# A change to a kernel

A Trainium2 kernel in raw Bass. Each change is traced through the code before it is run; then its result is given, and at the end why.

## The inputs

From the reference program:

~~~python
kernel_name = 'mk_gnn_resnorm_d2_gnn_r8_608ab7'
~~~

The reference program's inputs, by name, type and shape:

~~~text
x: float32 [1250, 512]
src: int32 [21250]
dst: int32 [21250]
edge_attr_128: float32 [21250, 128]
edge_attr_4: float32 [21250, 4]
edge_attr_8: float32 [21250, 8]
L0_gnn_W_up0: float32 [128, 128]
L0_gnn_W_up1: float32 [128, 128]
L0_gnn_W_mlp1: float32 [8, 64]
L0_gnn_W_mlp2: float32 [64, 64]
L0_gnn_W_mlp3: float32 [64, 64]
L0_gnn_W_mlp4: float32 [64, 512]
L0_gnn_W_out0: float32 [256, 128]
L0_gnn_W_out1: float32 [256, 128]
L1_gnn_We: float32 [3, 128, 512]
L1_gnn_be: float32 [3, 512]
L1_gnn_eps: float32 [3]
L1_gnn_W1: float32 [3, 512, 512]
L1_gnn_b1: float32 [3, 512]
L1_gnn_W2: float32 [3, 512, 512]
L1_gnn_b2: float32 [3, 512]
L1_gnn_gamma: float32 [3, 512]
L1_gnn_beta: float32 [3, 512]
L1_gnn_Wf: float32 [512, 512]
L1_gnn_bf: float32 [512]
~~~

## The kernel

This version passes the check below. Parts that the changes do not touch are left out, as marked.

~~~python
from contextlib import ExitStack
import concourse.bass as bass
from concourse import mybir
ALU = mybir.AluOpType
ACT = mybir.ActivationFunctionType
AX_X = mybir.AxisListType.X
F32 = mybir.dt.float32
F32R = mybir.dt.float32r
BF16 = mybir.dt.bfloat16
I32 = mybir.dt.int32
P = 128
QT = 4
RT = 3
QE = QT * P
SILU_2MOM = 1.679177
AVG_NEIGHBORS = 10.0
LN_EPS = 1e-5
RANGE_WORDS = 4
def build(nc, x, x_planes, src_t, dst_t, ea_t, ya, ef_t, W_up0, W_up1, W_m1, W_m2, W_m3, W_m4, W_out0, W_out1,
          We, We_next, be, be_next, eps, W1, b1, W2, b2, gamma, beta, Wf, bf, out):
    N, D = out.shape
    NT = x.shape[0] // P
    NP = NT * P
    ET = src_t.shape[1]
    NQ = ET // QT
    L = We.shape[0]
    MUL = W_up0.shape[0]
    HID = W_m2.shape[0]
    RB = W_m1.shape[0]
    FC = D // P
    PAIRS = NT // 2
    LAST_ROWS = N - (NT - 1) * P
    assert MUL == P and D == 512 and NT % 2 == 0 and 2 * HID == P and ea_t.shape[0] == P
    table_up = nc.dram_tensor("table_up", (NP, D), F32, kind="Internal").ap()
    table_h = nc.dram_tensor("table_h", (NP, D), F32, kind="Internal").ap()
    ea_parts = nc.dram_tensor("ea_parts", (ET, P, 2 * P), F32, kind="Internal").ap()
    with ExitStack() as ctx:
        def sb(name, shape, dt=F32):
            return ctx.enter_context(nc.sbuf_tensor(name, shape, dt))
        def sem(name):
            return ctx.enter_context(nc.semaphore(name))
        bank = [ctx.enter_context(nc.psum_tensor(f"bank{k}", [P, 512], F32)) for k in range(8)]
# ... lines 43 to 54 left out
        sums = sb("sums", [P, NT, 2 * D])
        idx = sb("idx", [P, QT], I32)
        gat = sb("gat", [P, QT, D])
        pre = sb("pre", [P, QT, D])
        e_parts = sb("e_parts", [P, QT, 2, D], F32R)
# ... lines 60 to 102 left out
        def carve(n):
            taken[0] += n
            return scratch[:, taken[0] - n:taken[0]]
# ... lines 106 to 115 left out
        s_blk, s_wb = sem("blocks_zeroed"), sem("block_weights_loaded")
        s_iota, s_const = sem("iota_made"), sem("consts_made")
        s_ind, s_cnt = sem("indicators_made"), sem("counts_made")
        s_d = sem("dve_chain")
# ... lines 120 to 127 left out
        s_tpw = sem("tpw_multiplied")
        s_g0 = [sem(f"first_gathered{j}") for j in range(QT)]
        s_idx0 = sem("first_idx_copied")
        s_msg, s_w2s, s_p2, s_dot = sem("messages_made"), sem("w2s_made"), sem("p2_made"), sem("dot_chain")
# ... lines 132 to 144 left out
        s_ea = [sem(f"ea_loaded{j}") for j in range(QT)]
        s_g1 = [sem(f"gathered{j}") for j in range(QT)]
        s_idx1 = sem("idx_copied")
        s_a, s_add, s_hi, s_lo, s_full = (sem("edge_multiplied"), sem("pre_made"), sem("e_hi_made"), sem("e_lo_made"),
# ... lines 149 to 161 left out
        block = ctx.enter_context(nc.Block())
        def node_range(eng, row, words):
            low = [0, 1, -L * NT * NQ, 0]
            high = [L * NT * NQ, L * NT * NQ, NQ, ET]
            return [eng.value_load(ranges[0:1, bass.ds(row * RANGE_WORDS + k, 1)], min_val=low[k], max_val=high[k])
                    for k in range(words)]
        def quad_of(step, off):
            return nc.s_assert_within(step + off, 0, NQ - 1,
                                      skip_runtime_bounds_check_because="the ranges are made of quads 0 .. NQ-1")
        def row_block(buffer, t, left):
            return buffer[:, bass.ds(t, 1), left:left + D].rearrange("p a n -> p (a n)")
        def rows_of(table, t):
            return table[bass.ds(t * P, P), :]
        @block.sync
        def _(sp):
# ... lines 177 to 192 left out
                sp.dma_start(wm2[g * HID:(g + 1) * HID, g * HID:(g + 1) * HID], W_m2).then_inc(s_wb, 16)
                sp.dma_start(wm3[g * HID:(g + 1) * HID, g * HID:(g + 1) * HID], W_m3).then_inc(s_wb, 16)
            sp.wait_ge(s_rng, 1)
            with sp.Fori(0, PAIRS) as i:
                for b in range(2):
                    start, end, off = node_range(sp, i * 2 + b, 3)
                    with sp.Fori(start, end) as step:
                        sp.wait_ge(s_mlp, step * 3 + 1)
                        sp.nop(nofuse=True)
                        sp.dma_start(ef_sb[:], ef_t[:, bass.ds(quad_of(step, off) * (QE // 2), QE // 2)]).then_inc(s_ef, 16)
                        sp.wait_ge(s_es_lo, step + 1)
                        sp.nop(nofuse=True)
                        sp.dma_start(ea_raw[:], ea_t[:, bass.ds(quad_of(step, off) * QE, QE)]).then_inc(s_er, 16)
            last_end = sp.value_load(ranges[0:1, (NT - 1) * RANGE_WORDS + 1:(NT - 1) * RANGE_WORDS + 2],
                                     min_val=1, max_val=L * NT * NQ)
            sp.wait_ge(s_mlp, last_end * 3 + 1)
            sp.nop(nofuse=True)
            sp.dma_start(ef_sb[:], ef_t[:, 0:QE // 2]).then_inc(s_ef, 16)
            with sp.Fori(0, PAIRS) as i:
                for b in range(2):
                    t = i * 2 + b
                    sp.wait_ge(s_h0, t + 1)
                    sp.nop(nofuse=True)
                    sp.dma_start(x_in[:, b, :], rows_of(x, t)).then_inc(s_x[b], 16)
                for b in range(2):
                    t = i * 2 + b
                    sp.wait_ge(s_rows0, t + 1)
                    sp.nop(nofuse=True)
                    sp.dma_start(rows_of(table_h, t), sums[:, bass.ds(t, 1), 0:D].rearrange("p a n -> p (a n)")).then_inc(s_tbl, 16)
            sp.wait_ge(s_esw, last_end * 16 + 16)
            sp.nop(nofuse=True)
            with sp.Fori(0, L) as l:
                with sp.Fori(0, PAIRS) as i:
                    for b in range(2):
                        start, end, off = node_range(sp, l * NT + i * 2 + b, 3)
                        with sp.Fori(start, end) as step:
                            for j in range(QT):
                                sp.wait_ge(s_a, (step + l) * QT + j + 1)
                                sp.nop(nofuse=True)
                                sp.dma_start(ea_slot[:, j, :].bitcast(F32), ea_parts[bass.ds(quad_of(step, off) * QT + j, 1), :, :]
                                             .rearrange("t p n -> p (t n)")).then_inc(s_ea[j], 16)
                done = sp.value_load(ranges[0:1, bass.ds((l * NT + NT - 1) * RANGE_WORDS + 1, 1)],
                                     min_val=1, max_val=L * NT * NQ)
                for j in range(QT):
                    sp.wait_ge(s_a, (done + l) * QT + j + 1)
                    sp.nop(nofuse=True)
                    sp.dma_start(ea_slot[:, j, :].bitcast(F32), ea_parts[j, :, :]).then_inc(s_ea[j], 16)
                sp.wait_ge(s_wsp, l * 2 + 2)
                sp.nop(nofuse=True)
                sp.dma_start(we_raw[:], We_next[bass.ds(l, 1), :, :].rearrange("a k n -> k (a n)")).then_inc(s_we, 16)
                with sp.Fori(0, NT) as t:
                    sp.wait_ge(s_rows, l * NT + t + 2)
                    sp.nop(nofuse=True)
                    sp.dma_start(rows_of(table_h, t), sums[:, bass.ds(t, 1), D:2 * D].rearrange("p a n -> p (a n)")).then_inc(s_tbl, 16)
            sp.dma_start(w1_sb[:], Wf.rearrange("(c p) n -> p c n", p=P)).then_inc(s_wf, 16)
            sp.dma_start(b1_bc[:], bf.partition_broadcast(P)).then_inc(s_wf, 16)
            with sp.Fori(0, NT - 1) as t:
                sp.wait_ge(s_frows, t + 3)
                sp.nop(nofuse=True)
                sp.dma_start(rows_of(out, t), sums[:, bass.ds(t, 1), 0:D].rearrange("p a n -> p (a n)")).then_inc(s_out, 16)
            sp.wait_ge(s_frows, NT + 2)
            sp.dma_start(out[(NT - 1) * P:N, :], sums[0:LAST_ROWS, NT - 1, 0:D]).then_inc(s_out, 16)
            sp.wait_ge(s_out, 16 * NT)
            sp.wait_ge(s_up_w, 32)
            sp.wait_ge(s_tbl, 16 * NT * (L + 1))
        @block.gpsimd
        def _(pool):
            nc.gpsimd.iota(iota_int, [[1, NP]], base=0, channel_multiplier=0).then_inc(s_iota, 1)
            nc.gpsimd.iota(q_int, [[0, NT], [1, NQ]], base=1, channel_multiplier=0).then_inc(s_iota, 1)
            nc.gpsimd.memset(ones[:], 1.0).then_inc(s_const, 1)
            nc.gpsimd.memset(zeros[:], 0.0).then_inc(s_const, 1)
            nc.gpsimd.memset(minus_half[:], -0.5).then_inc(s_const, 1)
            pool.wait_ge(s_const, 3)
            nc.gpsimd.affine_select(out=ident[:], in_=ones[:], compare_op=ALU.is_equal, fill=0.0, base=0,
                                    pattern=[[-1, P]], channel_multiplier=1).then_inc(s_const, 1)
            def gather_quad(table, column, count, freed, copied, landed):
                for j in range(0, QT, 2):
                    pool.wait_ge(freed, count * QT + j + 2)
                    nc.gpsimd.tensor_copy(idx[:, j:j + 2], src_idx[:, bass.ds(column + j, 2)]).then_inc(copied, 1)
                    pool.wait_ge(copied, count * (QT // 2) + j // 2 + 1)
                    pool.nop(nofuse=True)
                    for k in range(j, j + 2):
                        pool.indirect_dma_start(out=gat[:, k, :], out_offset=None, in_=table,
                                                in_offset=bass.IndirectOffsetOnAxis(ap=idx[:, k:k + 1], axis=0)
                                                ).then_inc(landed[k], 16)
            nc.gpsimd.memset(msg[:], 0.0).then_inc(s_msg, QT)
            nc.gpsimd.memset(e_full[:], 0.0).then_inc(s_full, 1)
            nc.gpsimd.memset(e_parts[:].rearrange("p a c n -> p (a c n)").bitcast(F32), 0.0).then_inc(s_mlo, QT)
            pool.wait_ge(s_rng, 1)
            pool.wait_ge(s_src, 16)
            pool.wait_ge(s_up_w, 32)
            with pool.Fori(0, PAIRS) as i:
                for b in range(2):
                    start, end, off = node_range(pool, i * 2 + b, 3)
                    with pool.Fori(start, end) as step:
                        gather_quad(table_up, quad_of(step, off) * QT, step, s_msg, s_idx0, s_g0)
            with pool.Fori(0, PAIRS) as i:
                for b in range(2):
                    pool.wait_ge(s_ln0, i * 2 + b + 1)
                    nc.gpsimd.tensor_tensor(rstd[:, b:b + 1], var_eps[:, b:b + 1], minus_half[:], ALU.pow).then_inc(s_rs0, 1)
            with pool.Fori(0, L) as l:
                pool.wait_ge(s_tbl, (l + 1) * (16 * NT))
                pool.nop(nofuse=True)
                with pool.Fori(0, PAIRS) as i:
                    for b in range(2):
                        start, end, off = node_range(pool, l * NT + i * 2 + b, 3)
                        with pool.Fori(start, end) as step:
                            gather_quad(table_h, quad_of(step, off) * QT, step, s_add, s_idx1, s_g1)
                with pool.Fori(0, PAIRS) as i:
                    for b in range(2):
                        pool.wait_ge(s_var, l * NT + i * 2 + b + 1)
                        nc.gpsimd.tensor_tensor(rstd[:, b:b + 1], var_eps[:, b:b + 1], minus_half[:], ALU.pow).then_inc(s_rs, 1)
            with pool.Fori(0, PAIRS) as i:
                for b in range(2):
                    pool.wait_ge(s_fvar, i * 2 + b + 3)
                    nc.gpsimd.tensor_tensor(rstd[:, b:b + 1], var_eps[:, b:b + 1], minus_half[:], ALU.pow).then_inc(s_frs, 1)
        @block.tensor
        def _(pe):
            def up_project(t):
                if t >= 4:
                    pe.wait_ge(s_up_ev, t - 3)
                for c in range(4):
                    last = nc.tensor.matmul(bank[4 + t % 4][:, c * P:(c + 1) * P], x_all[:, c, t * P:(t + 1) * P],
                                            wup[:, min(c, 1), :], start=True, stop=True)
                last.then_inc(s_up_mm, 1)
            pe.wait_ge(s_wu, 32)
            pe.wait_ge(s_xt[0], 16)
            for t in range(NT // 2):
                up_project(t)
            pe.wait_ge(s_ind, NT)
            pe.wait_ge(s_const, 4)
            for k in range(4):
                w = NT * ET // 4
                nc.tensor.matmul(bank[k][0:1, 0:w], ones[:, 0:1], ind_flat[:, k * w:(k + 1) * w],
                                 start=True, stop=True).then_inc(s_cnt, 1)
            pe.wait_ge(s_xt[1], 16)
            for t in range(NT // 2, NT):
                up_project(t)
            pe.wait_ge(s_w0, 16 * 6)
            def mlp(layer, at):
                if layer == 0:
                    pe.wait_ge(s_ef, at * 16 + 16)
                pe.wait_ge(s_silu, at * 3 + 3 + layer)
                w = (wm1, wm2, wm3)[layer]
                rhs = ef_sb[:] if layer == 0 else mlp_h[:, layer - 1, :]
                nc.tensor.matmul(bank[2 + layer % 2][:, 0:QE // 2], w[:], rhs, start=True, stop=True).then_inc(s_mlp, 1)
            def path_weights(step, j):
                g, half = j // 2, j % 2
                if j == 0:
                    pe.wait_ge(s_silu, step * 3 + 6)
                pe.wait_ge(s_msg, step * QT + j + 3)
                nc.tensor.matmul(bank[j % 2][:, :], mlp_h[g * HID:(g + 1) * HID, 2, half * P:(half + 1) * P],
                                 wm4[g * HID:(g + 1) * HID, :], start=True, stop=True).then_inc(s_tpw, 1)
            def visit_first(b, j, one_hots):
                h = one_hots[:, j, :]
                nc.tensor.matmul(bank[4 + 2 * b][:, :], h.bitcast(F32), msg[:, j, 0:D], start=False, stop=False)
                nc.tensor.matmul(bank[5 + 2 * b][:, :], h, e_parts[:, j, 1, :], start=False, stop=False)
                nc.tensor.matmul(bank[5 + 2 * b][:, :], h, e_parts[:, j, 0, :], start=False, stop=False).then_inc(s_b0, 1)
            def own_visit_first(b, j, step):
                pe.wait_ge(s_hot0, step * QT + j + 1)
                pe.wait_ge(s_mlo, step * QT + j + 1 + QT)
                visit_first(b, j, hot)
            def open_sums(banks):
                for k in banks:
                    nc.tensor.matmul(bank[k][:, :], zeros[:, 0:P], zeros[:, :], start=True, stop=False)
            def close_sums(banks, done):
                for k in banks:
                    last = nc.tensor.matmul(bank[k][:, :], zeros[:, 0:P], zeros[:, :], start=False, stop=True)
                last.then_inc(done, 1)
            pe.wait_ge(s_wb, 16 * 6)
# ... lines 363 to 368 left out
            with pe.Fori(0, PAIRS) as i:
                for b in range(2):
                    t = i * 2 + b
                    start, end = node_range(pe, t, 2)
                    pe.wait_ge(s_acc0, t + 1)
                    open_sums((4 + 2 * b, 5 + 2 * b))
# ... lines 375 to 391 left out
            def transpose_sums(t, b):
                pe.wait_ge(s_mi_a, t + 1)
                pe.wait_ge(s_mi_d, t + 1)
                for c in range(8):
                    last = nc.tensor.transpose(bank[2 * b + c // 4][:, (c % 4) * P:(c % 4 + 1) * P],
                                               m_in[:, b, c * P:(c + 1) * P], ident[:])
                last.then_inc(s_mtr, 1)
            def project(t, b):
                pe.wait_ge(s_mt_a, t + 1)
                pe.wait_ge(s_mt_d, t + 1)
                pe.wait_ge(s_h0, t + 1)
                pairs = [(0, 0, wo0, 0), (0, 1, wo0, 1)]
                for m in range(3):
                    pairs += [(1 + m, 2 + m, wo1, 0), (1 + m, 5 + m, wo1, 1)]
                for o, c, w, half in pairs:
                    last = nc.tensor.matmul(bank[4 + b][:, o * P:(o + 1) * P], m_t[:, b, c * P:(c + 1) * P],
                                            w[:, half, :], start=(half == 0), stop=(half == 1))
                last.then_inc(s_prj, 1)
# ... lines 410 to 416 left out
            for b in range(2):
                project(NT - 2 + b, b)
            def edge_products(at, count, j):
                pe.wait_ge(s_ea[j], count * 16 + 16)
                pe.wait_ge(s_add, at * QT + j + 1)
                for k, (a, w) in enumerate(((1, we_hi), (0, we_lo), (0, we_hi))):
                    last = nc.tensor.matmul(bank[j][:, :], ea_slot[:, j, a * P:(a + 1) * P], w[:],
                                            start=(k == 0), stop=(k == 2))
                last.then_inc(s_a, 1)
            def visit(b, j, step, one_hots):
                h = one_hots[:, j, :]
                if j < RT:
                    pe.wait_ge(s_lo, step * RT + j + 1)
                    nc.tensor.matmul(bank[4 + b][:, :], h, e_parts[:, j, 1, :], start=False, stop=False)
                    last = nc.tensor.matmul(bank[4 + b][:, :], h, e_parts[:, j, 0, :], start=False, stop=False)
                else:
                    pe.wait_ge(s_full, step + 1)
                    last = nc.tensor.matmul(bank[4 + b][:, :], h.bitcast(F32), e_full[:], start=False, stop=False)
                last.then_inc(s_b1, 1)
            def transposes(dst_bank, source, done):
                for c in range(FC):
                    last = nc.tensor.transpose(bank[dst_bank][:, c * P:(c + 1) * P], source[:, c * P:(c + 1) * P], ident[:])
                last.then_inc(done, 1)
            def dense(dst_bank, source_t, w, done):
                for c in range(FC):
                    last = nc.tensor.matmul(bank[dst_bank][:, :], source_t[:, c * P:(c + 1) * P], w[:, c, :],
                                            start=(c == 0), stop=(c == FC - 1))
                last.then_inc(done, 1)
            pe.wait_ge(s_h0, NT + 2)
            with pe.Fori(0, L) as l:
                pe.wait_ge(s_wsp, l * 2 + 2)
                pe.nop(nofuse=True)
                first_step = node_range(pe, l * NT, 1)[0]
                for j in range(QT):
                    edge_products(first_step, first_step + l, j)
                with pe.Fori(0, PAIRS) as i:
                    for b in range(2):
                        t = l * NT + i * 2 + b
                        start, end = node_range(pe, t, 2)
                        pe.wait_ge(s_acc1, t + 1)
                        open_sums((4 + b,))
# ... lines 458 to 466 left out
                pe.wait_ge(s_lw, l * (16 * 7) + 16 * 7)
                pe.nop(nofuse=True)
                def transpose_g(n, b):
                    pe.wait_ge(s_gi, n + 1)
                    transposes(b, g_in[:, b, :], s_gtr)
                def times_w1(n, b):
                    pe.wait_ge(s_gt, n + 1)
                    dense(2 + b, g_t[:, b, :], w1_sb, s_z1)
                def transpose_z(n, b):
                    pe.wait_ge(s_zi, n + 1)
                    transposes(4 + b, z_in[:, b, :], s_ztr)
                def times_w2(n, b):
                    pe.wait_ge(s_zt, n + 1)
                    pe.wait_ge(s_yb, n + 1)
                    dense(6 + b, z_t[:, b, :], w2_sb, s_z2)
# ... lines 482 to 497 left out
            def transpose_f(t, b):
                pe.wait_ge(s_fi, t + 1)
                transposes(b, g_in[:, b, :], s_ftr)
            def times_wf(t, b):
                pe.wait_ge(s_ft, t + 1)
                pe.wait_ge(s_fvar, t + 1)
                dense(2 + b, g_t[:, b, :], w1_sb, s_fm)
# ... lines 505 to 514 left out
        def _(act):
# ... lines 516 to 527 left out
            def silu(layer, at):
                act.wait_ge(s_mlp, at * 3 + 4 + layer)
                if layer == 2:
                    act.wait_ge(s_tpw, at * QT + QT)
                scale = float(RB) ** -0.5 if layer == 0 else SILU_2MOM * float(HID) ** -0.5
                nc.scalar.activation(mlp_h[:, layer, :], bank[2 + layer % 2][:, 0:QE // 2], ACT.Silu,
                                     scale=scale).then_inc(s_silu, 1)
            for layer in range(3):
                silu(layer, 0)
            with act.Fori(0, PAIRS) as i:
                for b in range(2):
                    t = i * 2 + b
                    start, end, off = node_range(act, t, 3)
                    with act.Fori(start, end) as step:
                        for j in range(QT):
                            act.wait_ge(s_w2s, step * QT + j + 1)
                            act.wait_ge(s_b0, (step + t) * QT + j + 1 + 2 * QT)
                            for m in range(3):
                                last = nc.scalar.mul(msg[:, j, (2 + m) * P:(3 + m) * P], w2s[:, j, :],
                                                     y_attr[:, bass.ds(quad_of(step, off) * QT + j, 1), 1 + m:2 + m]
                                                     .rearrange("p a c -> p (a c)"))
                            last.then_inc(s_p2, 1)
# ... lines 550 to 559 left out
                        act.wait_ge(s_es_lo, step + 2)
                        act.nop(nofuse=True)
                        act.dma_start(ea_parts[bass.ds(quad_of(step, off) * QT, QT), :, :].rearrange("t p n -> p t n"),
                                      ea_split.bitcast(F32).rearrange("p (t n) -> p t n", t=QT)).then_inc(s_esw, 16)
                    act.wait_ge(s_closed0, t + 1)
                    for c in range(2):
                        last = nc.scalar.copy(sums[:, bass.ds(t, 1), c * D:(c + 1) * D].rearrange("p a n -> p (a n)"),
                                              bank[4 + 2 * b + c][:, :])
                    last.then_inc(s_acc0, 1)
            def copy_sums(t, b):
                act.wait_ge(s_mtr, t + 1)
                nc.scalar.copy(m_in[:, b, 0:D], sums[:, bass.ds(t, 1), 0:D].rearrange("p a n -> p (a n)")).then_inc(s_mi_a, 1)
            def save_sums_t(t, b):
                act.wait_ge(s_mtr, t + 3)
                act.wait_ge(s_prj, t + 1)
                nc.scalar.copy(m_t[:, b, 0:D], bank[2 * b][:, :]).then_inc(s_mt_a, 1)
            def keep_first(t, b):
                act.wait_ge(s_h0, t + 3)
                nc.scalar.copy(h_first[:, bass.ds(t, 1), :], h_now[:, bass.ds(t, 1), :]).then_inc(s_h0c, 1)
            act.wait_ge(s_acc0, NT + 2)
            copy_sums(0, 0)
# ... lines 581 to 592 left out
            with act.Fori(0, L) as l:
                act.wait_ge(s_rows, l * NT + 1)
                act.nop(nofuse=True)
                act.dma_start(w1_sb[:], W1[bass.ds(l, 1), :, :].rearrange("a (c p) n -> p (a c) n", p=P)).then_inc(s_lw, 16)
                act.dma_start(w2_sb[:], W2[bass.ds(l, 1), :, :].rearrange("a (c p) n -> p (a c) n", p=P)).then_inc(s_lw, 16)
                for tile, rows in ((b1_bc, b1), (b2_bc, b2), (gamma_bc, gamma), (beta_bc, beta), (be_bc, be_next)):
                    act.dma_start(tile[:], rows[bass.ds(l, 1), :].rearrange("a n -> (a n)").partition_broadcast(P)).then_inc(s_lw, 16)
                with act.Fori(0, PAIRS) as i:
                    for b in range(2):
                        t = l * NT + i * 2 + b
                        start, end = node_range(act, t, 2)
                        with act.Fori(start, end) as step:
                            for j in range(QT):
# ... lines 606 to 611 left out
                        act.wait_ge(s_closed1, t + 1)
                        nc.scalar.copy(sums[:, bass.ds(i * 2 + b, 1), 0:D].rearrange("p a n -> p (a n)"),
                                       bank[4 + b][:, :]).then_inc(s_acc1, 1)
                def save_g_t(n, b):
                    act.wait_ge(s_gtr, n + 3)
                    act.wait_ge(s_z1, n + 1)
                    nc.scalar.copy(g_t[:, b, :], bank[b][:, :]).then_inc(s_gt, 1)
                def save_z_t(n, b):
                    act.wait_ge(s_ztr, n + 3)
                    act.wait_ge(s_z2, n + 1)
                    nc.scalar.activation(z_t[:, b, :], bank[4 + b][:, :], ACT.Relu).then_inc(s_zt, 1)
                def relu_y(n, b):
                    act.wait_ge(s_yb, n + 3)
                    nc.scalar.activation(y_buf[:, b, :], y_buf[:, b, :], ACT.Relu).then_inc(s_yr, 1)
# ... lines 626 to 636 left out
            def copy_f(t, b):
                act.wait_ge(s_rows, t + ((L - 1) * NT + 2))
                act.wait_ge(s_ftr, t + 1)
                nc.scalar.copy(g_in[:, b, :], h_now[:, bass.ds(t, 1), :].rearrange("p a n -> p (a n)")).then_inc(s_fi, 1)
            def save_f_t(t, b):
                act.wait_ge(s_ftr, t + 3)
                act.wait_ge(s_fm, t + 1)
                nc.scalar.copy(g_t[:, b, :], bank[b][:, :]).then_inc(s_ft, 1)
# ... lines 645 to 654 left out
        def _(dve):
            chain = [0]
            def link(ins):
                chain[0] += 1
                ins.then_inc(s_d, 1)
                dve.wait_ge(s_d, chain[0])
            V = nc.vector
# ... lines 662 to 671 left out
            link(V.tensor_copy(dst_f[:], dst_int[:]))
            link(V.tensor_scalar(tile_int, dst_int[:, 0:ET], P.bit_length() - 1, None, ALU.arith_shift_right))
            link(V.tensor_copy(tile_f, tile_int))
            for t in range(NT):
                V.tensor_scalar(ind[:, t, :], tile_f, float(t), None, ALU.is_equal).then_inc(s_ind, 1)
            for k in range(4):
                w = NT * ET // 4
                dve.wait_ge(s_cnt, k + 1)
                link(V.tensor_reduce(cnt[0:1, k * w // QT:(k + 1) * w // QT],
                                     bank[k][0:1, 0:w].rearrange("p (q j) -> p q j", j=QT), AX_X, ALU.add))
            (has, first, last, lo, hi, carry, flag, gt, start, count, cum, end, off, ccol, keep, cum1, prev, tmp, hn, ln) = \
                [rv[0:1, k, :] for k in range(20)]
            held = cnt.rearrange("p (t q) -> p t q", t=NT)
            link(V.tensor_scalar(held, held, 1.0, None, ALU.min))
            link(V.tensor_reduce(has, held, AX_X, ALU.max))
            link(V.tensor_tensor(cand, held, q_up, ALU.mult))
            link(V.tensor_reduce(last, cand, AX_X, ALU.max))
            link(V.tensor_scalar(last, last, -1.0, None, ALU.add))
            link(V.tensor_scalar(q_up, q_up, -1.0, float(NQ + 1), ALU.mult, ALU.add))
            link(V.tensor_tensor(cand, held, q_up, ALU.mult))
            link(V.tensor_reduce(first, cand, AX_X, ALU.max))
            link(V.tensor_scalar(first, first, -1.0, float(NQ), ALU.mult, ALU.add))
            link(V.tensor_scalar(keep, has, -1.0, 1.0, ALU.mult, ALU.add))
            link(V.tensor_tensor(hn, has, last, ALU.mult))
            link(V.tensor_tensor_scan(hi, keep, hn, 0.0, ALU.mult, ALU.add))
            link(V.memset(carry, 0.0))
            link(V.tensor_copy(carry[:, 1:NT], hi[:, 0:NT - 1]))
            link(V.tensor_tensor(ln, has, first, ALU.mult))
            link(V.tensor_tensor(tmp, keep, carry, ALU.mult))
            link(V.tensor_tensor(lo, ln, tmp, ALU.add))
            link(V.tensor_tensor(flag, lo, carry, ALU.is_equal))
            link(V.tensor_tensor(gt, hi, carry, ALU.is_gt))
            link(V.tensor_tensor(flag, flag, gt, ALU.mult))
            link(V.memset(flag[:, 0:1], 0.0))
            link(V.tensor_tensor(start, lo, flag, ALU.add))
            link(V.tensor_tensor(count, hi, start, ALU.subtract))
            link(V.tensor_scalar(count, count, 1.0, None, ALU.add))
            link(V.memset(keep, 1.0))
            link(V.tensor_tensor_scan(end, keep, count, 0.0, ALU.mult, ALU.add))
            link(V.tensor_tensor(cum, end, count, ALU.subtract))
            link(V.tensor_scalar(ccol, carry, float(QT), float(-ET), ALU.mult, ALU.add))
            link(V.tensor_tensor(ccol, ccol, flag, ALU.mult))
            link(V.tensor_scalar(ccol, ccol, float(ET), None, ALU.add))
            for l in range(L):
                if l:
                    link(V.tensor_scalar(cum, cum, end_total, None, ALU.add))
                    link(V.tensor_scalar(end, end, end_total, None, ALU.add))
                else:
                    end_total = prev[:, 0:1]
                    link(V.tensor_copy(end_total, end[:, NT - 1:NT]))
                link(V.tensor_copy(r_f[:, l, :, 0], cum))
                link(V.tensor_copy(r_f[:, l, :, 1], end))
                link(V.tensor_tensor(r_f[:, l, :, 2], start, cum, ALU.subtract))
                link(V.tensor_copy(r_f[:, l, :, 3], ccol))
            V.tensor_copy(ranges[:], r_f[:].rearrange("p l t k -> p (l t k)")).then_inc(s_rng, 1)
            dve.wait_ge(s_y, 16)
            link(V.tensor_scalar(y_attr[:], y_attr[:], SILU_2MOM * float(HID) ** -0.5, None, ALU.mult))
            dve.wait_ge(s_w0, 16 * 6)
            link(V.tensor_scalar(wo0[:, 1, :], wo0[:, 1, :], 3.0 ** -0.5, None, ALU.mult))
            link(V.tensor_scalar(eps_bc[:], eps_bc[:], 1.0, None, ALU.add))
            def one_hot(target, column, t, done):
                V.tensor_scalar(target, node_iota[:, bass.ds(t * P, P)], dst_f[:, bass.ds(column, 1)], None,
                                ALU.is_equal).then_inc(done, 1)
            dve.wait_ge(s_rng, 1)
            with dve.Fori(0, PAIRS) as i:
                for b in range(2):
                    t = i * 2 + b
                    start, end, off, carried = node_range(dve, t, 4)
                    for j in range(QT):
                        dve.wait_ge(s_b0, (start + t) * QT + j + 1)
                        one_hot(hot_c[:, j, :], carried + j, t, s_hotc0)
                    with dve.Fori(start, end) as step:
                        def low_part(j):
                            dve.wait_ge(s_mhi, step * QT + j + 1)
                            V.tensor_tensor(e_parts[:, j, 1, :], msg[:, j, D:2 * D], e_parts[:, j, 0, :].bitcast(F32),
                                            ALU.subtract).then_inc(s_mlo, 1)
                        for j in range(QT):
                            tile = step * QT + j
                            column = quad_of(step, off) * QT + j
                            y = [y_attr[:, bass.ds(column, 1), k:k + 1].rearrange("p a c -> p (a c)") for k in range(4)]
                            s = [gat[:, j, k * P:(k + 1) * P] for k in range(4)]
                            w = [bank[j % 2][:, k * P:(k + 1) * P] for k in range(4)]
                            dot_j = dot[:, j, :]
                            dve.wait_ge(s_g0[j], step * 16 + 16)
                            V.tensor_scalar(dot_j, s[1], y[1], None, ALU.mult).then_inc(s_dot, 1)
                            dve.wait_ge(s_tpw, tile + 1 + QT)
                            dve.wait_ge(s_p2, tile + 1)
                            V.tensor_tensor(w2s[:, j, :], w[1], s[0], ALU.mult).then_inc(s_w2s, 1)
                            dve.wait_ge(s_dot, tile * 3 + 1)
                            V.scalar_tensor_tensor(dot_j, s[2], y[2], dot_j, ALU.mult, ALU.add).then_inc(s_dot, 1)
                            dve.wait_ge(s_b0, (step + t) * QT + j + 1 + 2 * QT)
                            one_hot(hot[:, j, :], column, t, s_hot0)
                            V.scalar_tensor_tensor(msg[:, j, 0:P], w[0], y[0], s[0], ALU.mult, ALU.mult)
                            dve.wait_ge(s_dot, tile * 3 + 2)
                            V.scalar_tensor_tensor(dot_j, s[3], y[3], dot_j, ALU.mult, ALU.add).then_inc(s_dot, 1)
                            V.scalar_tensor_tensor(msg[:, j, 5 * P:8 * P].rearrange("p (m u) -> p m u", m=3),
                                                   w[2].unsqueeze(1).to_broadcast([P, 3, P]), y[0],
                                                   gat[:, j, P:4 * P].rearrange("p (m u) -> p m u", m=3),
                                                   ALU.mult, ALU.mult)
                            dve.wait_ge(s_dot, tile * 3 + 3)
                            V.tensor_tensor(msg[:, j, P:2 * P], w[3], dot_j, ALU.mult).then_inc(s_msg, 1)
                            if j >= 1:
                                low_part(j - 1)
                        parts = ea_split.rearrange("p (t c n) -> p t c n", t=QT, c=2)
                        dve.wait_ge(s_es_hi, step + 1)
                        V.tensor_tensor(parts[:, :, 1, :], ea_raw.rearrange("p (t n) -> p t n", t=QT),
                                        parts[:, :, 0, :].bitcast(F32), ALU.subtract).then_inc(s_es_lo, 1)
                        low_part(QT - 1)
            def row_stats(b, source, counter, base, var_done):
                V.bn_stats(stats[:, b, :], source).then_inc(counter, 1)
                dve.wait_ge(counter, base + 1)
                dve.nop(nofuse=True)
                V.bn_aggr(mean_var[:, b, :], stats[:, b, :]).then_inc(counter, 1)
                dve.wait_ge(counter, base + 2)
                V.tensor_scalar(var_eps[:, b:b + 1], mean_var[:, b, 1:2], LN_EPS, None, ALU.add).then_inc(var_done, 1)
            def copy_sums(t, b):
                dve.wait_ge(s_mtr, t + 1)
                V.tensor_copy(m_in[:, b, D:2 * D], sums[:, bass.ds(t, 1), D:2 * D].rearrange("p a n -> p (a n)")).then_inc(s_mi_d, 1)
            def save_sums_t(t, b):
                dve.wait_ge(s_mtr, t + 3)
                dve.wait_ge(s_prj, t + 1)
                V.tensor_copy(m_t[:, b, D:2 * D], bank[2 * b + 1][:, :]).then_inc(s_mt_d, 1)
            def finish_first(t, b):
                scale = (2.0 * MUL) ** -0.5 / AVG_NEIGHBORS
                dve.wait_ge(s_prj, t + 3)
                dve.wait_ge(s_x[b], (t - b) * 8 + 16)
                V.scalar_tensor_tensor(y_buf[:, b, 0:P], bank[4 + b][:, 0:P], scale, x_in[:, b, 0:P],
                                       ALU.mult, ALU.add).then_inc(s_n0, 1)
                V.scalar_tensor_tensor(y_buf[:, b, P:D].rearrange("p (v m) -> p m v", m=3),
                                       bank[4 + b][:, P:D].rearrange("p (m v) -> p m v", m=3), scale,
                                       x_in[:, b, P:D].rearrange("p (v m) -> p m v", m=3),
                                       ALU.mult, ALU.add).then_inc(s_n0, 1)
                dve.wait_ge(s_n0, t * 4 + 2)
                row_stats(b, y_buf[:, b, :], s_n0, t * 4 + 2, s_ln0)
                now = h_now[:, bass.ds(t, 1), :].rearrange("p a n -> p (a n)")
                dve.wait_ge(s_rs0, t + 1)
                V.tensor_scalar(now, y_buf[:, b, :], mean_var[:, b, 0:1], rstd[:, b:b + 1],
                                ALU.subtract, ALU.mult).then_inc(s_h0, 1)
                dve.wait_ge(s_h0, t + 3)
                dve.wait_ge(s_mi_a, t + 1)
                V.tensor_tensor(sums[:, bass.ds(t, 1), 0:D].rearrange("p a n -> p (a n)"), now, be_bc[:],
                                ALU.add).then_inc(s_rows0, 1)
            dve.wait_ge(s_acc0, NT + 2)
            copy_sums(0, 0)
            copy_sums(1, 1)
            save_sums_t(0, 0)
            with dve.Fori(0, PAIRS - 1) as i:
                for b in range(2):
                    t = i * 2 + b
                    save_sums_t(t + 1, 1 - b)
                    copy_sums(t + 2, b)
                    finish_first(t, b)
            save_sums_t(NT - 1, 1)
            for b in range(2):
                finish_first(NT - 2 + b, b)
            def split_we():
                V.tensor_copy(we_hi[:], we_raw[:]).then_inc(s_wsp, 1)
                dve.wait_ge(s_wsp, wsp_wait)
                V.tensor_tensor(we_lo[:], we_raw[:], we_hi[:].bitcast(F32), ALU.subtract).then_inc(s_wsp, 1)
            wsp_wait = 1
            dve.wait_ge(s_we, 16)
            split_we()
            with dve.Fori(0, L) as l:
                with dve.Fori(0, PAIRS) as i:
                    for b in range(2):
                        node_tile = i * 2 + b
                        t = l * NT + node_tile
                        start, end, off, carried = node_range(dve, t, 4)
                        for j in range(QT):
                            dve.wait_ge(s_b1, (start + t) * QT + j + 1)
                            one_hot(hot_c[:, j, :], carried + j, node_tile, s_hotc1)
                        with dve.Fori(start, end) as step:
                            def low_part(j):
                                dve.wait_ge(s_hi, step * RT + j + 1)
                                V.scalar_tensor_tensor(e_parts[:, j, 1, :], pre[:, j, :], 0.0,
                                                       e_parts[:, j, 0, :].bitcast(F32), ALU.max,
                                                       ALU.subtract).then_inc(s_lo, 1)
                            for j in range(QT):
                                dve.wait_ge(s_g1[j], step * 16 + 16)
                                dve.wait_ge(s_a, (step + l) * QT + j + 1 + QT)
                                if j >= RT:
                                    dve.wait_ge(s_full, step + 1)
                                else:
                                    dve.wait_ge(s_lo, step * RT + j + 1)
                                V.tensor_tensor(pre[:, j, :], bank[j][:, :], gat[:, j, :], ALU.add).then_inc(s_add, 1)
                                dve.wait_ge(s_b1, (step + t) * QT + j + 1 + 2 * QT)
                                one_hot(hot[:, j, :], quad_of(step, off) * QT + j, node_tile, s_hot1)
                                if j >= 1:
                                    low_part(j - 1)
                dve.wait_ge(s_we, l * 16 + 32)
                dve.wait_ge(s_acc1, l * NT + NT + 2)
                wsp_wait = l * 2 + 3
                split_we()
                def make_g(t, b):
                    n = l * NT + t
                    dve.wait_ge(s_gtr, n + 1)
                    V.scalar_tensor_tensor(g_in[:, b, :], row_block(h_now, t, 0), eps_bc[:, bass.ds(l, 1)],
                                           row_block(sums, t, 0), ALU.mult, ALU.add).then_inc(s_gi, 1)
                def make_z(t, b):
                    n = l * NT + t
                    dve.wait_ge(s_z1, n + 3)
                    dve.wait_ge(s_ztr, n + 1)
                    V.tensor_tensor(z_in[:, b, :], bank[2 + b][:, :], b1_bc[:], ALU.add).then_inc(s_zi, 1)
                def finish(t, b):
                    n = l * NT + t
                    y = y_buf[:, b, :]
                    dve.wait_ge(s_z2, n + 3)
                    V.tensor_tensor(y, bank[6 + b][:, :], b2_bc[:], ALU.add).then_inc(s_yb, 1)
                    dve.wait_ge(s_yr, n + 1)
                    row_stats(b, y, s_n1, n * 4, s_var)
                    V.scalar_tensor_tensor(y, y, mean_var[:, b, 0:1], gamma_bc[:], ALU.subtract, ALU.mult).then_inc(s_n1, 1)
                    dve.wait_ge(s_n1, n * 4 + 3)
                    dve.wait_ge(s_rs, n + 1)
                    V.scalar_tensor_tensor(row_block(h_now, t, 0), y, rstd[:, b:b + 1], beta_bc[:],
                                           ALU.mult, ALU.add).then_inc(s_n1, 1)
                    dve.wait_ge(s_n1, n * 4 + 4)
                    V.tensor_tensor(row_block(sums, t, D), row_block(h_now, t, 0), be_bc[:], ALU.add).then_inc(s_rows, 1)
                dve.wait_ge(s_lw, l * (16 * 7) + 16 * 7)
                for b in range(2):
                    make_g(b, b)
                make_z(0, 0)
                with dve.Fori(0, PAIRS - 1) as i:
                    for b in range(2):
                        t = i * 2 + b
                        make_z(t + 1, 1 - b)
                        make_g(t + 2, b)
                        finish(t, b)
                make_z(NT - 1, 1)
                for b in range(2):
                    finish(NT - 2 + b, b)
            def finish_out(t, b):
                y = y_buf[:, b, :]
                dve.wait_ge(s_fm, t + 3)
                dve.wait_ge(s_frows, t + 1)
                V.tensor_tensor(y, bank[2 + b][:, :], b1_bc[:], ALU.add).then_inc(s_fn, 1)
                dve.wait_ge(s_fn, t * 4 + 1)
                V.tensor_tensor(y, y, row_block(h_first, t, 0), ALU.add).then_inc(s_fn, 1)
                dve.wait_ge(s_fn, t * 4 + 2)
                row_stats(b, y, s_fn, t * 4 + 2, s_fvar)
                dve.wait_ge(s_frs, t + 1)
                V.tensor_scalar(row_block(sums, t, 0), y, mean_var[:, b, 0:1], rstd[:, b:b + 1],
                                ALU.subtract, ALU.mult).then_inc(s_frows, 1)
            dve.wait_ge(s_wf, 32)
            with dve.Fori(0, PAIRS) as i:
                for b in range(2):
                    finish_out(i * 2 + b, b)
def kernel(x, src, dst, edge_attr_128, edge_attr_4, edge_attr_8, L0_gnn_W_up0, L0_gnn_W_up1, L0_gnn_W_mlp1,
           L0_gnn_W_mlp2, L0_gnn_W_mlp3, L0_gnn_W_mlp4, L0_gnn_W_out0, L0_gnn_W_out1, L1_gnn_We, L1_gnn_be, L1_gnn_eps,
           L1_gnn_W1, L1_gnn_b1, L1_gnn_W2, L1_gnn_b2, L1_gnn_gamma, L1_gnn_beta, L1_gnn_Wf, L1_gnn_bf):
    import numpy as np
    import concourse.bacc as bacc
    from concourse.bass_utils import run_bass_kernel_spmd as run
    x, src, dst = np.asarray(x), np.asarray(src), np.asarray(dst)
    ea, y4, ef = np.asarray(edge_attr_128), np.asarray(edge_attr_4), np.asarray(edge_attr_8)
    n, d = x.shape
    e = src.shape[0]
# ... lines 928 to 934 left out
    arrays = {
# ... lines 936 to 943 left out
        "W_m3": L0_gnn_W_mlp3, "W_m4": L0_gnn_W_mlp4, "W_out0": L0_gnn_W_out0, "W_out1": L0_gnn_W_out1,
        "We": L1_gnn_We, "We_next": np.roll(np.asarray(L1_gnn_We), -1, axis=0), "be": L1_gnn_be, "be_next": np.roll(np.asarray(L1_gnn_be), -1, axis=0), "eps": L1_gnn_eps,
        "W1": L1_gnn_W1, "b1": L1_gnn_b1, "W2": L1_gnn_W2, "b2": L1_gnn_b2, "gamma": L1_gnn_gamma,
        "beta": L1_gnn_beta, "Wf": L1_gnn_Wf, "bf": L1_gnn_bf,
# ... lines 948 to 950 left out
    args = [nc.dram_tensor(k, v.shape, mybir.dt.from_np(v.dtype), kind="ExternalInput").ap() for k, v in arrays.items()]
    out = nc.dram_tensor("out_0", (n, d), F32, kind="ExternalOutput").ap()
# ... lines 953 to 956 left out
~~~

## The check

Each version is built for the chip and then run in the instruction-level simulator with its race detector on. The run must end, and the outputs must be finite and agree with the reference within bounds. A version can fail by a data race, a semaphore race, a deadlock, NaN or inf, wrong values, a read of memory that it has not written, or a refusal by the build. The simulator fills memory that was never written with NaN and refuses most reads of bytes that still belong to an earlier tile.

## Change 1, to the kernel above

~~~diff
--- before.py
+++ after.py
@@ -267,14 +267,27 @@
                                     pattern=[[-1, P]], channel_multiplier=1).then_inc(s_const, 1)
             def gather_quad(table, column, count, freed, copied, landed):
                 for j in range(0, QT, 2):
-                    pool.wait_ge(freed, count * QT + j + 2)
+                    for k in range(j, j + 2):
+                        pool.wait_ge(landed[k], count * 16 + 16)
                     nc.gpsimd.tensor_copy(idx[:, j:j + 2], src_idx[:, bass.ds(column + j, 2)]).then_inc(copied, 1)
                     pool.wait_ge(copied, count * (QT // 2) + j // 2 + 1)
-                    pool.nop(nofuse=True)
                     for k in range(j, j + 2):
+                        pool.wait_ge(freed, count * QT + k + 1)
+                        pool.nop(nofuse=True)
                         pool.indirect_dma_start(out=gat[:, k, :], out_offset=None, in_=table,
                                                 in_offset=bass.IndirectOffsetOnAxis(ap=idx[:, k:k + 1], axis=0)
                                                 ).then_inc(landed[k], 16)
+            nc.gpsimd.memset(idx[:], 0).then_inc(s_const, 1)
+            pool.wait_ge(s_const, 5)
+            for landed in (s_g0, s_g1):
+                for k in range(QT):
+                    if landed is s_g1:
+                        pool.wait_ge(s_g0[k], 16)
+                    pool.indirect_dma_start(out=gat[:, k, :], out_offset=None, in_=x,
+                                            in_offset=bass.IndirectOffsetOnAxis(ap=idx[:, k:k + 1], axis=0)
+                                            ).then_inc(landed[k], 16)
+            for k in range(QT):
+                pool.wait_ge(s_g1[k], 16)
             nc.gpsimd.memset(msg[:], 0.0).then_inc(s_msg, QT)
             nc.gpsimd.memset(e_full[:], 0.0).then_inc(s_full, 1)
             nc.gpsimd.memset(e_parts[:].rearrange("p a c n -> p (a c n)").bitcast(F32), 0.0).then_inc(s_mlo, QT)
@@ -752,7 +765,7 @@
                             s = [gat[:, j, k * P:(k + 1) * P] for k in range(4)]
                             w = [bank[j % 2][:, k * P:(k + 1) * P] for k in range(4)]
                             dot_j = dot[:, j, :]
-                            dve.wait_ge(s_g0[j], step * 16 + 16)
+                            dve.wait_ge(s_g0[j], step * 16 + 32)
                             V.tensor_scalar(dot_j, s[1], y[1], None, ALU.mult).then_inc(s_dot, 1)
                             dve.wait_ge(s_tpw, tile + 1 + QT)
                             dve.wait_ge(s_p2, tile + 1)
@@ -837,6 +850,7 @@
                         node_tile = i * 2 + b
                         t = l * NT + node_tile
                         start, end, off, carried = node_range(dve, t, 4)
+                        _ = node_range(dve, t, 4)
                         for j in range(QT):
                             dve.wait_ge(s_b1, (start + t) * QT + j + 1)
                             one_hot(hot_c[:, j, :], carried + j, node_tile, s_hotc1)
@@ -847,7 +861,7 @@
                                                        e_parts[:, j, 0, :].bitcast(F32), ALU.max,
                                                        ALU.subtract).then_inc(s_lo, 1)
                             for j in range(QT):
-                                dve.wait_ge(s_g1[j], step * 16 + 16)
+                                dve.wait_ge(s_g1[j], step * 16 + 32)
                                 dve.wait_ge(s_a, (step + l) * QT + j + 1 + QT)
                                 if j >= RT:
                                     dve.wait_ge(s_full, step + 1)
~~~

### Trace

1. The diff, hunk by hunk.
   - `gather_quad`: the wait on `freed` before the `idx` copy becomes two waits on `landed[k]`. A per-k `freed` wait plus the nop now stands before each gather. It touches `idx`, `gat`, `s_msg`/`s_add`, `s_g0`/`s_g1`.
   - After `ident`: a memset of `idx` raises `s_const` to 5. Eight priming gathers from `x` into `gat` give every `s_g0[k]` and `s_g1[k]` 16, with waits.
   - DVE first phase: the wait on `s_g0[j]` goes from `step * 16 + 16` to `+ 32`.
   - DVE second phase: an extra `_ = node_range(dve, t, 4)`.
   - DVE second phase: the wait on `s_g1[j]` goes to `step * 16 + 32`.

2. `gat` reuse in the first phase. `s_msg` starts at 4 from `memset(msg[:], 0.0).then_inc(s_msg, QT)`, and DVE adds 1 per tile.
   - Step 0, k=0..3 waits for 1, 2, 3, 4, all met by the memset.
   - At step 5, k=2 the wait is 23. The last reader of `gat[:, 2]` is tile 4*4+2=18, which leaves 4+19=23. That is exact.
   - At last step S-1 the value is 4(S-1)+k+1, reached by tile k of step S-2.
   - Does the increment cover all reads of `gat`? It rides the final `V.tensor_tensor(msg[:, j, P:2 * P], w[3], dot_j, ...)`. The earlier reads of `s[0]` to `s[3]` precede it on VectorE, which the Trainium skill's TensorE page calls strict FIFO.
   - For odd k the old threshold was this same number. Even k loses one spare tile of slack, and its own tile's increment still closes it.

3. `gat` reuse in the second phase. `s_add` is raised by `V.tensor_tensor(pre[:, j, :], bank[j][:, :], gat[:, j, :], ALU.add)`, the only printed reader of `gat` there. The first `edge_products` waits `at * QT + j + 1`, up to 4 at step 0, where no earlier step has added, so an initial 4 is likely on a line left out. With it, tile (s-1, k) gives 4s+k+1, the new wait. `step` is cumulative over layers through `V.tensor_scalar(cum, cum, end_total, ...)`, so layer 1's first step continues the count.

4. `idx` reuse: can the copy overwrite offsets that a gather still reads? The copy now comes before the `freed` wait.
   - At step 0, `landed[k]` must be 16, which priming provides.
   - At step 1 it must be 32: prime plus step 0's gather, complete. At step 7 it is 128, prime plus seven gathers.
   - A full count means that the DMA has landed, so its offsets were read. Columns j and j+1 are both waited for before `idx[:, j:j + 2]` is written.
   - At the phase change the copy checks only `s_g1`, while the last `s_g0` gathers used `idx`. `pool.wait_ge(s_tbl, (l + 1) * (16 * NT))` precedes it. `s_tbl` follows `s_rows0`, which follows DVE's `s_g0` waits for all four j of the last step. Closed.

5. Copy to gather. `copied` must reach 2*count + j//2 + 1, one increment per copy: 1, 2, then 3, 4. Both gathers follow that wait in the Pool stream. The nop now follows the register-valued `freed` wait and directly precedes the DMA, as it did before. `src_idx` is covered by `pool.wait_ge(s_src, 16)` before the loops.

6. Priming operands. `memset(idx[:], 0)` writes all of [P, 4] I32, and `pool.wait_ge(s_const, 5)` waits for 3+1+1. Offsets are 0, so each partition reads row 0 of `x`. `x` is an external input with D columns, since `rows_of(x, t)` fills `x_in[:, b, :]`, whose `P:D` part is used. The destination `gat[:, k, :]` is [P, D] F32. Indirect DMA from GpSimd is the legal path. These DMAs follow constant waits without a nop; `sp.wait_ge(s_frows, NT + 2)` before a DMA has that form too.

7. Are the priming writes ordered with each other and with later ones? The `s_g0` round writes k=0..3 disjointly. The second round waits `s_g0[k] >= 16` before overwriting `gat[:, k]`. The closing loop waits every `s_g1[k] >= 16`. The first real copy and gather come later on Pool, so both `gat` and `idx` are quiet.

8. `s_const` gains a fifth increment with no wait after the affine select. PE waits for 4, needing `ident`. Could the memset's increment stand in for it? Each Q7 core takes its instructions in order, and completion needs all eight, so memset completion implies that the select is complete. Value 4 therefore still includes `ident`. The two instructions touch different buffers.

9. DVE thresholds. `s_g0[j]` is 16 + 16*(step+1) when the step's gather has landed, equal to `step * 16 + 32`: 32 at step 0, 48 at step 1, 176 at step 9. Could a later gather's partial increments meet it? Gather step+1 on the same k is issued only after `s_msg` shows that DVE consumed this tile, past its wait. The prime was at its full 16 before the first real gather. The `s_g1` case is identical with `s_add`, and the last step S-1 gives 16*S+16, prime plus S gathers.

10. Can the order stall? Pool at (s, j) needs landings of its own issued gathers, its own copy, then tile (s-1, k) consumed. DVE for that tile needs gather (s-1, k), issued earlier. No wait points forward. Priming needs only `s_const` and its own DMAs, so the memsets of `msg`, `e_full` and `e_parts` still happen.

11. The extra `node_range` reads four words of `ranges`, written before `s_rng` and waited for by DVE. The row and bounds match the line above, so the asserts hold. Nothing uses `_`; four short-lived registers are added while the used values stay bound. No printed line gives a register limit, and no semaphore moves.

12. Priming runs before `pool.wait_ge(s_rng, 1)`, earlier than `gat` was written before. Would setup data live there? `gat = sb("gat", ...)` is its own allocation, but the line defining `scratch` is left out, so an alias cannot be decided. No printed setup line names `gat`.

13. Weighing. No printed access loses its order and every shifted count agrees with the prime. The riskiest new access is the early `idx` copy against gathers in flight, closed by `pool.wait_ge(landed[k], count * 16 + 16)`. Small doubts remain over the hidden scratch placement and the extra register loads. The forecast is a pass.

Verdict before the run: it passes the check (chance of passing: 84 in 100).

### Result

The version passed the check.

## Why change 1 passed

A near version failed with a data race:

~~~text
RaceCondition: Single-core race (core 0)
WRITE(idx) without proper synchronization with prior op READ(idx) that updates gathered0 to 16, but this WRITE only waited on gathered0 >= 0.
Prior Instruction I-668 :  PL DMACopy out=[dt.float32@gat_set:[[2048, 128], [1, 512]]] in=[dt.float32@in_x_set:[[512, 1280], [1, 512]], dt.int32@idx_set:[[4, 128], [1, 1]], R[Pool_last_index_666]] queue=qPoolDynamic mode=Copy oob_is_err=True cce_op=AluOpType.bypass single_packet=False ant_dge_precooked=False  update:S[gathered0]+=16
Current Instruction I-750 :  PL TensorCopy out=[dt.int32@idx_set:[[4, 128], [1, 2]]] in=[dt.int32@src_idx_set:R[Pool_tmp_757][[168, 128], [1, 2]]]  update:S[first_idx_copied]++1
~~~

From that version to this one:

~~~diff
--- before.py
+++ after.py
@@ -287,4 +287,6 @@
                                             in_offset=bass.IndirectOffsetOnAxis(ap=idx[:, k:k + 1], axis=0)
                                             ).then_inc(landed[k], 16)
+            for k in range(QT):
+                pool.wait_ge(s_g1[k], 16)
             nc.gpsimd.memset(msg[:], 0.0).then_inc(s_msg, QT)
             nc.gpsimd.memset(e_full[:], 0.0).then_inc(s_full, 1)
~~~

The likeliest break was the first `tensor_copy` into `idx`. Eight priming gathers take offsets from `idx`: four increment `s_g0`, then four increment `s_g1`. In the first phase `gather_quad` is called with `landed` bound to `s_g0`, so its new `pool.wait_ge(landed[k], count * 16 + 16)` proves only the first four complete. What covers the other four is `pool.wait_ge(s_g1[k], 16)` over all k, ahead of the memsets and the loops.

The near version lacks exactly that loop. Its message pairs I-668, a priming gather that reads `idx` and raises `gathered0`, which is `s_g1[0]`, with I-750, the copy that raises `first_idx_copied`. It reports that the write only waited on `gathered0 >= 0`. The same loop also keeps the first real gathers from writing `gat[:, k, :]` while the second priming round may still be writing it; that pair was not run.

The deciding rule is that a DMA issued earlier on Pool is not finished just because a later Pool instruction follows it; a wait for its full semaphore count shows that it is. The message shows the checker applying it, and the Trainium skill's page on DMA bandwidth and descriptors states that the full 16 means all data landed. After the loop, both `idx` and `gat` are quiet.

The trace in hindsight. Step 7 decided it: it names the closing loop on `s_g1[k] >= 16` and concludes that `gat` and `idx` are quiet. The recount agrees: threshold 23 at step 5 with k=2, 128 for the `landed` wait at step 7, counted from 0, and 4(S-1)+k+1 at the last step. Step 13 ranked the `landed[k]` wait as the line closing the early copy; step 7's loop is the other half, which the near run exposes. Step 3 rested on left-out lines for the initial 4 of `s_add`, and step 12 left the placement of `scratch` open. The pass settles both for the checker; a chip run was not run.

To carry over. When priming DMAs are added that read a shared offset buffer and increment several semaphore sets, check that the first overwrite of that buffer follows a full-count wait on every set, not only on the set that the next phase's waits name.
